# A change to a kernel

A Trainium2 kernel in Tile for eight cores. Each change is traced through the code before it is run; then its result is given, and at the end why.

## The inputs

From the reference program:

~~~python
kernel_name = 'mk_adj_preln_d1_adj_r2_5f6166'
_drawn_inputs = setup_float32
def setup_float32(seed: int=0):
    np.random.seed(seed)
    _w = jnp.asarray
    def _rec_inputs():
        import jax
        import jax.numpy as jnp
        _gk = jax.random.key(0)
        x = 7.22e-05 + 1 * jax.random.normal(jax.random.fold_in(_gk, 1), (64, 128, 1024), jnp.float32)
        _a = jax.random.bernoulli(jax.random.fold_in(_gk, 2), 0.03125, (128, 128))
        _a = jnp.logical_or(_a, jnp.swapaxes(_a, -1, -2))
        _a = jnp.logical_or(_a, jnp.eye(128, dtype=bool))
        _af = _a.astype(jnp.float32)
        _af = _af * jax.random.uniform(jax.random.fold_in(_gk, 3), (128, 128), jnp.float32, 0.05, 0.27663)
        adj = _af
        return (x, adj)
    x, adj = _rec_inputs()
    def _L0_gnn_setup():
        import jax, jax.numpy as jnp
        import numpy as np
        N, B, T = (1024, 16, 128)
        key = jax.random.key(0)
        k1, k2, k3, k4 = jax.random.split(key, 4)
        x = jax.random.normal(k1, (B, T, N), dtype=jnp.float32)
        weight = jax.random.normal(k2, (T, T), dtype=jnp.float32) * (1.0 / np.sqrt(T))
        bias = jax.random.normal(k3, (T,), dtype=jnp.float32) * 0.01
        u = jax.random.uniform(k4, (N * N, 2), dtype=jnp.float32, minval=1e-06, maxval=1.0 - 1e-06)
        gumbel = -jnp.log(-jnp.log(u))
        return {'x': x, 'weight': weight, 'bias': bias, 'gumbel': gumbel}
    _L0_gnn_all = _L0_gnn_setup()
    _L0_gnn_in = {k: v for k, v in _L0_gnn_all.items() if k in ('bias', 'gumbel')}
    del _L0_gnn_all
    return {'x': x, 'adj': adj, 'L0_gnn_bias': _L0_gnn_in['bias'], 'L0_gnn_gumbel': _L0_gnn_in['gumbel']}
def setup_float32(seed=0):
    import zlib
    import numpy as np
    out = dict(_drawn_inputs(seed))
    spreads = {}
    factors = {'L0_gnn_bias': 6.683, 'L0_gnn_gumbel': 5.902}
    for name, (base, spread) in spreads.items():
        noise = np.random.default_rng([zlib.crc32(name.encode()), seed]).standard_normal(out[name].shape)
        drawn = base * np.exp(spread * noise) if base else spread * noise
        out[name] = jnp.asarray(drawn.astype(out[name].dtype))
    for name, factor in factors.items():
        out[name] = (out[name] * factor).astype(out[name].dtype)
    return out
def setup_inputs():
    return {k: jnp.asarray(v).astype(jnp.bfloat16) for k, v in setup_float32(0).items()}
~~~

## The kernel

This version passes the check below.

~~~python
from concourse import mybir
import concourse.bass as bass
from concourse.libnrt import PhysicalAddress, logical_to_physical_core_id, get_dma_mask_from_physical
G = [list(range(8))]
BF = mybir.dt.bfloat16
F32 = mybir.dt.float32
U8 = mybir.dt.uint8
ALU = mybir.AluOpType
ACT = mybir.ActivationFunctionType
NB = 8
def input_shard_spec():
    return {"x": (("core_a", "core_b", "hbm"), None, None)}
def peers(arm):
    rank = arm.logical % 8
    base = arm.logical - rank
    out = []
    for r in range(8):
        pa = PhysicalAddress.from_phys(logical_to_physical_core_id(base + r))
        out.append((pa.pnc, pa.rid, get_dma_mask_from_physical(arm.pa.phys, pa.phys)))
    return rank, out
def kernel(tc, ins, outs):
    nc = tc.nc
    x, wt, bias, gum = ins["x"], ins["adj"], ins["L0_gnn_bias"], ins["L0_gnn_gumbel"]
    out = outs[0]
    Pool = mybir.EngineType.Pool
    SP = mybir.EngineType.SP
    V, S, T, P = nc.vector, nc.scalar, nc.tensor, nc.gpsimd
    with tc.sbuf_pool(name="sbuf", bufs=1) as pool, tc.psum_pool(name="ps", bufs=8) as pp:
        def bank():
            return pp.tile([128, 512], F32, name="bank")
        def tl(shape, dt, name):
            return pool.tile(shape, dt, name=name)
        xs = tl([128, NB, 1024], BF, "xs")
        u = tl([128, NB, 1024], BF, "u")
        xw = tl([128, 8, NB, 128], BF, "xw")
        recv = tl([128, 7, NB, 1024], BF, "recv")
        slot = lambda i, a, b: recv[:, i, a:b, :].rearrange("p a b -> p (a b)")
        gc = slot(0, 0, 2).rearrange("p (k q j c) -> p k q j c", k=8, q=4, c=2)
        gr = slot(0, 2, 4)
        gp = slot(0, 4, 6).rearrange("p (c k d) -> p c k d", c=2, k=8)
        junk, junk2 = slot(1, 0, 1), slot(1, 2, 3)
        dg = slot(1, 1, 2).rearrange("p (b t) -> p b t", b=NB)
        nm8 = [slot(5, c, c + 1).bitcast(U8).rearrange("p (r k d) -> p r k d", r=8, k=2) for c in range(4)]
        nmb = slot(6, 0, 8).rearrange("p (k n) -> p k n", k=8)
        a2a = tl([128, 8, 128], BF, "a2a")
        hs = tl([128, 8, 128], BF, "hs")
        xnt = tl([128, 128], BF, "xnt")
        xno = tl([128, 128], BF, "xno")
        xna = tl([128, 8, 128], BF, "xna")
        nmo = tl([128, 8, 128], BF, "nmo")
        nmo8 = tl([128, 8, 128], U8, "nmo8")
        adjo = tl([128, 8, 128], BF, "adjo")
        ngd = tl([128, 8, 128], F32, "ngd")
        ngs = tl([128, 8, 128], F32, "ngs")
        cm = ngd
        qt = ngd[:].rearrange("p k d -> p (k d)").rearrange("p (a b) -> p a b", a=2)
        wo = tl([128, 8, 128], BF, "wo")
        wsd = tl([128, 4, 8, 32], BF, "wsd")
        wa = [tl([128, 8, 8, 32], BF, f"wa{q}") for q in range(4)]
        drow = tl([128, 128], F32, "drow")
        q0row = tl([128, 8, 32], F32, "q0row")
        dcol1 = tl([128, 1], F32, "dcol1")
        dcol = tl([128, 8, 1], F32, "dcol")
        idb = tl([128, 128], BF, "idb")
        idn = tl([128, 128], BF, "idn")
        idf = tl([128, 128], F32, "idf")
        onesb = tl([128, 1], BF, "onesb")
        onesf = tl([128, 128], F32, "onesf")
        ebig = tl([128, 128], BF, "ebig")
        wsb = tl([128, 128], BF, "wsb")
        wb = tl([128, NB, 128], BF, "wb")
        bsb = tl([128, 1], F32, "bsb")
        bsbb = tl([128, 1], BF, "bsbb")
        st = tl([128, NB, 2, 6], F32, "st")
        mv = tl([128, NB, 2], F32, "mv")
        rstd = tl([128, NB], F32, "rstd")
        asum = tl([128, NB], F32, "asum")
        nmean = tl([128, NB], F32, "nmean")
        epst = tl([128, 1], F32, "epst")
        sq = tl([128, 128], F32, "sq")
        rn = tl([128, 1], F32, "rn")
        dtmp = tl([128, 128], F32, "dtmp")
        fl = lambda t, a, b: t[:, a:b, :].rearrange("p k d -> p (k d)")
        pid = nc.sync.partition_id()
        pidp = P.partition_id()
        xv = x.rearrange("b t n -> t b n")
        gcp = gum.rearrange("(q k j z m) c -> q j k z (m c)", q=4, k=8, j=32, z=4)
        gvr = gum.rearrange("(i j) c -> i (j c)", j=1024)
        with tc.manual_schedule(), tc.collective(replica_groups=G, shared_outs=[a2a[:], xna[:], dcol[:], q0row[:]] + nm8 + [w[:] for w in wa], sems=12) as cc:
            def bcast(dst, src, i, pat="R p f -> S p R f", **kw):
                return cc.remote_dma_broadcast_einops(dst, src, remote_sem=cc.sems[i], **(kw or dict(repeat=pat)))
            for b in range(NB):
                nc.sync.dma_start(out=xs[:, b, :], in_=xv[:, b, :])
                if b == 1:
                    nc.sync.dma_start(out=wsb[:], in_=wt[:, :])
            for q in range(4):
                nc.sync.dma_start(out=gr[32 * q:32 * q + 32, :], in_=gvr[bass.ds(pid * 32 + q * 256, 32), :])
            for q2 in range(4):
                for q in range(4):
                    nc.sync.dma_start(out=gc[32 * q2:32 * q2 + 32, :, q, :, :].rearrange("p k j c -> p k (j c)"), in_=gcp[q2][:, :, q, bass.ds(pid * 64, 64)])
            nc.sync.dma_start(out=bsbb[:], in_=bias.rearrange("(t o) -> t o", o=1))
            def diag(t, v, base):
                P.memset(t[:], base)
                P.affine_select(out=t[:], in_=t[:], compare_op=ALU.not_equal, fill=v, base=0, pattern=[[-1, 128]], channel_multiplier=1)
            diag(idb, 1.0, 0.0)
            diag(idn, -1.0, 0.0)
            diag(idf, 1.0, 0.0)
            diag(ebig, 1e30, 0.0)
            P.memset(onesb[:], 1.0)
            P.memset(onesf[:], 1.0)
            V.memset(epst[:], 1e-5)
            S.activation(out=rstd[:, 0:1], in_=epst[:], func=ACT.Sqrt)
            h0, h1 = bank(), bank()
            col = lambda t, b: t[:, b:b + 1]
            mean = {}
            def dve_sum(b):
                V.tensor_scalar(out=junk2, in0=xs[:, b, :], scalar1=1.0, scalar2=0.0, op0=ALU.mult, op1=ALU.add, accum_out=col(asum, b))
                V.tensor_scalar(out=col(nmean, b), in0=col(asum, b), scalar1=-1.0 / 1024, scalar2=None, op0=ALU.mult)
                mean[b] = (col(nmean, b), ALU.add)
            def act_sum(b):
                S.activation(out=junk, in_=xs[:, b, :], func=ACT.Identity, accum_out=col(asum, b))
                S.activation(out=col(nmean, b), in_=col(asum, b), func=ACT.Copy, scale=-1.0 / 1024)
                mean[b] = (col(nmean, b), ALU.add)
            def act_sq(b):
                S.activation(out=junk, in_=xs[:, b, :], func=ACT.Square, bias=col(nmean, b), accum_out=mv[:, b, 1:2])
                S.activation(out=col(rstd, b), in_=mv[:, b, 1:2], func=ACT.Sqrt, scale=1.0 / 1024, bias=epst[:])
            def bn(b):
                for h in range(2):
                    V.bn_stats(out=st[:, b, h, :], in_=xs[:, b, 512 * h:512 * h + 512])
                V.bn_aggr(out=mv[:, b, :], in_=st[:, b, :, :])
                mean[b] = (mv[:, b, 0:1], ALU.subtract)
            def act_std(b):
                S.activation(out=col(rstd, b), in_=mv[:, b, 1:2], func=ACT.Sqrt, bias=epst[:])
            def mku(b):
                m, op0 = mean[b]
                V.tensor_scalar(out=u[:, b, :].rearrange("p (r q j) -> p r q j", r=8, q=4), in0=xs[:, b, :].rearrange("p (q r j) -> p r q j", q=4, r=8),
                                scalar1=m, scalar2=0.0, op0=op0, op1=ALU.max)
            def rec(b):
                V.reciprocal(out=col(rstd, b), in_=col(rstd, b))
            def mkdg(b, e):
                e.tensor_scalar(out=dg[:, b, :], in0=idb[:], scalar1=col(rstd, b), scalar2=None, op0=ALU.mult)
            def mkwb(b, e):
                e.tensor_scalar(out=wb[:, b, :], in0=wsb[:], scalar1=col(rstd, b), scalar2=None, op0=ALU.mult)
            def hmm(b):
                for h, hp in ((0, h0), (1, h1)):
                    T.matmul(hp[:], lhsT=dg[:, b, :], rhs=u[:, b, 512 * h:512 * h + 512], start=b == 0, stop=b == NB - 1)
            xwps = {}
            def xwmm(b, h):
                ps = xwps[b, h] = bank()
                for i in range(4):
                    k = 4 * h + i
                    T.matmul(ps[:, 128 * i:128 * i + 128], lhsT=u[:, b, 128 * k:128 * k + 128], rhs=wb[:, b, :], start=i == 0, stop=i == 3)
            def xwev(b, h):
                S.copy(xw[:, 4 * h:4 * h + 4, b, :], xwps[b, h][:].rearrange("p (k o) -> p k o", k=4))
            dve_sum(0)
            act_sq(0)
            mku(0)
            bn(1)
            mku(1)
            act_sum(2)
            act_std(1)
            act_sq(2)
            rec(0)
            bn(3)
            mku(3)
            mku(2)
            rec(1)
            rec(2)
            act_sum(4)
            act_std(3)
            act_sq(4)
            mkdg(0, P)
            mkwb(0, P)
            mkdg(1, P)
            mkdg(2, P)
            mkwb(1, P)
            hmm(0)
            hmm(1)
            xwmm(0, 0)
            xwmm(0, 1)
            hmm(2)
            bn(5)
            mku(5)
            rec(3)
            mku(4)
            rec(4)
            mkdg(3, P)
            mkdg(4, P)
            hmm(3)
            hmm(4)
            xwmm(1, 0)
            xwmm(1, 1)
            act_sum(6)
            act_std(5)
            act_sq(6)
            bn(7)
            mku(7)
            rec(5)
            mkdg(5, V)
            mku(6)
            act_std(7)
            rec(6)
            mkdg(6, V)
            rec(7)
            mkdg(7, V)
            hmm(5)
            hmm(6)
            hmm(7)
            grv = gr.rearrange("p (q r j c) -> p c q r j", q=4, r=8, c=2)
            for c in range(2):
                for q in range(4):
                    P.tensor_copy(gp[:, c, :, 32 * q:32 * q + 32], grv[:, c, q, :, :])
            P.tensor_tensor(out=gp[:, 1, bass.ds(pidp, 1), :], in0=gp[:, 1, bass.ds(pidp, 1), :], in1=ebig[:].unsqueeze(1), op=ALU.subtract)
            V.tensor_copy(fl(hs, 0, 4), h0[:])
            S.copy(fl(hs, 4, 8), h1[:])
            inc = bcast(a2a[:], hs[:], 0, rearrange="R p S f -> S p R f")
            cc.wait_inc(cc.sems[0], inc, acquire=[a2a[:]])
            for b in range(2, 8):
                mkwb(b, V)
            V.tensor_tensor(out=ngd[:].rearrange("p k (q j) -> p k q j", q=4), in0=gc[:, :, :, :, 1], in1=gc[:, :, :, :, 0], op=ALU.subtract)
            gps = [bank(), bank()]
            for k in range(8):
                o = gps[k // 4][:, 128 * (k % 4):128 * (k % 4) + 128]
                T.matmul(o, lhsT=gp[:, 1, k, :], rhs=idb[:], start=k % 4 == 0, stop=False, skip_group_check=True)
                T.matmul(o, lhsT=gp[:, 0, k, :], rhs=idn[:], start=False, stop=k % 4 == 3, skip_group_check=True)
            for h in range(2):
                V.tensor_tensor(out=fl(ngs, 4 * h, 4 * h + 4), in0=gps[h][:], in1=fl(ngd, 4 * h, 4 * h + 4), op=ALU.min)
            for b in (0, 1):
                xwev(b, 0)
                xwev(b, 1)
            sp = bank()
            for r in range(8):
                T.matmul(sp[:, 0:128], lhsT=a2a[:, r, :], rhs=idb[:], start=r == 0, stop=r == 7)
            S.activation(out=sq[:], in_=sp[:, 0:128], func=ACT.Square, accum_out=rn[:])
            S.activation(out=rn[:], in_=rn[:], func=ACT.Sqrt)
            V.tensor_scalar(out=rn[:], in0=rn[:], scalar1=6.4e-11, scalar2=None, op0=ALU.max)
            V.reciprocal(out=rn[:], in_=rn[:])
            V.tensor_scalar(out=xnt[:], in0=sp[:, 0:128], scalar1=rn[:], scalar2=None, op0=ALU.mult)
            xwmm(2, 0)
            npz = bank()
            T.matmul(npz[:, 0:128], lhsT=xnt[:], rhs=idb[:], start=True, stop=True)
            V.tensor_copy(xno[:], npz[:, 0:128])
            inc = bcast(xna[:], xno[:], 1)
            cc.wait_inc(cc.sems[1], inc, acquire=[xna[:]])
            xwev(2, 0)
            for b, h in ((2, 1), (3, 0), (3, 1)):
                xwmm(b, h)
                xwev(b, h)
            sims = [bank(), bank()]
            for k in range(8):
                T.matmul(sims[k // 4][:, 128 * (k % 4):128 * (k % 4) + 128], lhsT=xna[:, k, :], rhs=xno[:], start=k % 4 == 0, stop=k % 4 == 3)
            for c in range(4):
                V.tensor_tensor(out=fl(nmo8, 2 * c, 2 * c + 2), in0=sims[c // 2][:, 256 * (c % 2):256 * (c % 2) + 256], in1=fl(ngs, 2 * c, 2 * c + 2), op=ALU.is_gt)
                inc = bcast(nm8[c].rearrange("p r k d -> p r (k d)"), fl(nmo8, 2 * c, 2 * c + 2), 2 + c)
                S.copy(fl(nmo, 2 * c, 2 * c + 2), fl(nmo8, 2 * c, 2 * c + 2))
            for c in range(4):
                cc.wait_inc(cc.sems[2 + c], inc, acquire=[nm8[c]])
            def mkadj(h):
                V.tensor_tensor(out=fl(adjo, 4 * h, 4 * h + 4), in0=sims[h][:], in1=fl(ngd, 4 * h, 4 * h + 4), op=ALU.is_gt)
            def cast(k, e, a=0, b=8):
                o = nmb[:, k, 128 * a:128 * b].rearrange("p (r d) -> p r d", d=128)
                i = nm8[k // 2][:, a:b, k % 2, :]
                (S.copy if e is S else e.tensor_copy)(o, i)
            mkadj(0)
            for b, h in ((4, 0), (4, 1)):
                xwmm(b, h)
                xwev(b, h)
            for b, h in ((5, 0), (5, 1), (6, 0), (6, 1), (7, 0), (7, 1)):
                xwmm(b, h)
            cast(0, V)
            cast(1, S)
            cast(2, V)
            cast(3, P)
            xwev(5, 0)
            xwev(5, 1)
            cast(4, V)
            cast(5, S)
            cast(6, V)
            cast(7, S, 0, 4)
            cast(7, P, 4, 8)
            mkadj(1)
            for b, h in ((6, 0), (6, 1), (7, 0), (7, 1)):
                xwev(b, h)
            cps = [bank(), bank()]
            for k in range(8):
                for m in range(8):
                    T.matmul(cps[m // 4][:, 128 * (m % 4):128 * (m % 4) + 128], lhsT=nmb[:, k, 128 * m:128 * m + 128], rhs=nmo[:, k, :],
                             start=k == 0 and m % 4 == 0, stop=k == 7 and m % 4 == 3, skip_group_check=True)
            def wquart(a, b):
                for h in range(2):
                    V.tensor_tensor(out=cm[:, 4 * h:4 * h + 4, a:b], in0=cps[h][:].rearrange("p (m d) -> p m d", m=4)[:, :, a:b], in1=adjo[:, 4 * h:4 * h + 4, a:b], op=ALU.mult)
            def wsend(q):
                return bcast(wa[q][:].rearrange("p r k j -> p r (k j)"), wsd[:, q, :, :].rearrange("p k j -> p (k j)"), 7 + q)
            wquart(0, 32)
            S.activation(out=wsd[:, 0, :, :], in_=cm[:, :, 0:32], func=ACT.Square)
            incq = wsend(0)
            wquart(32, 128)
            S.activation(out=wo[:], in_=cm[:], func=ACT.Square)
            dpc = bank()
            for k in range(8):
                T.matmul(dpc[:, 0:1], lhsT=wo[:, k, :], rhs=onesb[:, 0:1], start=k == 0, stop=k == 7)
            S.activation(out=dcol1[:], in_=dpc[:, 0:1], func=ACT.Sqrt)
            V.tensor_scalar(out=dcol1[:], in0=dcol1[:], scalar1=1.0, scalar2=None, op0=ALU.max)
            V.reciprocal(out=dcol1[:], in_=dcol1[:])
            V.scalar_tensor_tensor(out=dcol1[:], in0=dpc[:, 0:1], scalar=1.5, in1=dcol1[:], op0=ALU.is_gt, op1=ALU.mult)
            inc = bcast(dcol[:], dcol1[:], 6)
            cc.wait_inc(cc.sems[6], inc, acquire=[dcol[:]])
            V.tensor_scalar(out=dtmp[:], in0=idf[:], scalar1=dcol1[:], scalar2=None, op0=ALU.mult)
            dp = bank()
            T.matmul(dp[:, 0:128], lhsT=onesf[:], rhs=dtmp[:], start=True, stop=True)
            S.copy(drow[:], dp[:, 0:128])
            inc = bcast(q0row[:], drow[:, 0:32], 11)
            cc.wait_inc(cc.sems[11], inc, acquire=[q0row[:]])
            cc.wait_inc(cc.sems[7], incq, acquire=[wa[0][:]])
            def wscale(q, ks, e):
                for k in ks:
                    if e is S:
                        S.activation(out=wa[q][:, :, k, :], in_=wa[q][:, :, k, :], func=ACT.Copy, scale=dcol[:, k, :])
                    else:
                        V.tensor_scalar(out=wa[q][:, :, k, :], in0=wa[q][:, :, k, :], scalar1=dcol[:, k, :], scalar2=None, op0=ALU.mult)
            wscale(0, (0, 1, 3, 4, 6), V)
            wscale(0, (2, 5, 7), S)
            for q in range(1, 4):
                db = drow[:, 32 * q:32 * q + 32].unsqueeze(1).broadcast_to([128, 8, 32])
                V.tensor_tensor(out=wsd[:, q, :, :], in0=wo[:, :, 32 * q:32 * q + 32], in1=db, op=ALU.mult)
                wsend(q)
            for q in range(1, 4):
                cc.wait_inc(cc.sems[7 + q], incq, acquire=[wa[q][:]])
            V.tensor_copy(bsb[:], bsbb[:])
            res = u[:].rearrange("p b n -> p (b n)").rearrange("p (q b n) -> p q b n", q=4, b=NB)
            q0b = q0row[:].rearrange("p r j -> p (r j)").unsqueeze(1).broadcast_to([128, 2, 256])
            for q in range(4):
                for bp in range(4):
                    ps = bank()
                    for i in range(2):
                        for k in range(8):
                            T.matmul(ps[:, 256 * i:256 * i + 256], lhsT=xw[:, k, 2 * bp + i, :], rhs=wa[q][:, :, k, :], start=i == 0 and k == 0, stop=i == 1 and k == 7, skip_group_check=True)
                    xo = xs[:, 2 * bp:2 * bp + 2, 256 * q:256 * q + 256]
                    pin = ps[:].rearrange("p (b n) -> p b n", b=2)
                    if q == 0:
                        tt = qt[:, bp % 2, :].rearrange("p (b n) -> p b n", b=2)
                        V.tensor_tensor(out=tt, in0=pin, in1=q0b, op=ALU.mult)
                        pin = tt
                    V.scalar_tensor_tensor(out=res[:, q, 2 * bp:2 * bp + 2, :], in0=pin, scalar=bsb[:, 0:1], in1=xo, op0=ALU.add, op1=ALU.add)
                    if bp == 1 and q < 3:
                        wscale(q + 1, (0, 1, 3, 4, 6), V)
                        wscale(q + 1, (2, 5, 7), S)
        pieces = [(0, 0, 2), (0, 2, 4), (0, 4, 6), (0, 6, 8)] + [(q, h, h + 4) for q in range(1, 4) for h in (0, 4)]
        NP = len(pieces)
        rv = recv[:].rearrange("p r b n -> p r (b n)").rearrange("p r (q b n) -> p r q b n", q=4, b=NB)
        def view(t, q, a, b):
            return t[:, q, a:b, :]
        with tc.collective(replica_groups=G, shared_outs=[recv[:]], sems=7 * NP) as cc:
            for arm in tc.SwitchCoreId([Pool], n=128):
                rank, ps = peers(arm)
                p = ps[0]
                if rank != 0:
                    for i, pc in enumerate(pieces):
                        cc.remote_dma(view(rv[:, rank - 1], *pc), view(res, *pc), remote_sem=cc.sems[(rank - 1) * NP + i], pid=p[0], routing_id=p[1], dma_engine_mask=p[2])
                else:
                    cc.wait_entry_barrier(synchronizes=[recv[:]])
                    for i, pc in enumerate(pieces):
                        for r in range(1, 8):
                            cc.wait_inc(cc.sems[(r - 1) * NP + i], 16 if r < 4 else 8, acquire=[view(rv[:, r - 1], *pc)])
        o = out.rearrange("(r b) t n -> t r b n", r=8)
        pid2 = nc.sync.partition_id()
        for arm in tc.Switch({SP: pid2}, 8):
            if arm == 0:
                for i, (q, a, b) in enumerate(pieces):
                    for r in (0, 1, 4, 5, 2, 3, 6, 7):
                        src = res if r == 0 else rv[:, r - 1]
                        nc.sync.dma_start(out=o[:, r, a:b, 256 * q:256 * q + 256], in_=view(src, q, a, b))
~~~

## The check

Each version is built for the chip and then run in the instruction-level simulator with its race detector on. The run must end, and the outputs must be finite and agree with the reference within bounds. A version can fail by a data race, a semaphore race, a deadlock, NaN or inf, wrong values, a read of memory that it has not written, or a refusal by the build. The simulator fills memory that was never written with NaN and refuses most reads of bytes that still belong to an earlier tile. Tile gives a tile its slot at its first write; tiles of one tag take their slots in the order in which the code first writes them, while other ready work may be reordered; a deadlock over slots is found when the kernel is built.

## Change 1, to the kernel above

~~~diff
--- before.py
+++ after.py
@@ -25,7 +25,7 @@
     Pool = mybir.EngineType.Pool
     SP = mybir.EngineType.SP
     V, S, T, P = nc.vector, nc.scalar, nc.tensor, nc.gpsimd
-    with tc.sbuf_pool(name="sbuf", bufs=1) as pool, tc.psum_pool(name="ps", bufs=8) as pp:
+    with tc.sbuf_pool(name="sbuf", bufs=1) as pool, tc.psum_pool(name="ps", bufs=7) as pp:
         def bank():
             return pp.tile([128, 512], F32, name="bank")
         def tl(shape, dt, name):
@@ -35,13 +35,14 @@
         xw = tl([128, 8, NB, 128], BF, "xw")
         recv = tl([128, 7, NB, 1024], BF, "recv")
         slot = lambda i, a, b: recv[:, i, a:b, :].rearrange("p a b -> p (a b)")
-        gc = slot(0, 0, 2).rearrange("p (k q j c) -> p k q j c", k=8, q=4, c=2)
-        gr = slot(0, 2, 4)
-        gp = slot(0, 4, 6).rearrange("p (c k d) -> p c k d", c=2, k=8)
-        junk, junk2 = slot(1, 0, 1), slot(1, 2, 3)
-        dg = slot(1, 1, 2).rearrange("p (b t) -> p b t", b=NB)
-        nm8 = [slot(5, c, c + 1).bitcast(U8).rearrange("p (r k d) -> p r k d", r=8, k=2) for c in range(4)]
-        nmb = slot(6, 0, 8).rearrange("p (k n) -> p k n", k=8)
+        gc = slot(0, 2, 4).rearrange("p (k q j c) -> p k q j c", k=8, q=4, c=2)
+        gr = slot(0, 4, 6)
+        gp = slot(0, 6, 8).rearrange("p (c k d) -> p c k d", c=2, k=8)
+        junk, junk2 = slot(1, 2, 3), slot(1, 4, 5)
+        dg = slot(1, 3, 4).rearrange("p (b t) -> p b t", b=NB)
+        nm8 = [slot(5, 2 + c, 3 + c).bitcast(U8).rearrange("p (r k d) -> p r k d", r=8, k=2) for c in range(4)]
+        nmb = [slot(6, 2 + k, 3 + k) for k in range(6)] + [slot(4, 2 + k, 3 + k) for k in range(2)]
+        rv = recv[:].rearrange("p r b n -> p r (b n)").rearrange("p r (q b n) -> p r q b n", q=4, b=NB)
         a2a = tl([128, 8, 128], BF, "a2a")
         hs = tl([128, 8, 128], BF, "hs")
         xnt = tl([128, 128], BF, "xnt")
@@ -79,6 +80,7 @@
         epst = tl([128, 1], F32, "epst")
         sq = tl([128, 128], F32, "sq")
         rn = tl([128, 1], F32, "rn")
+        dmask = tl([128, 1], F32, "dmask")
         dtmp = tl([128, 128], F32, "dtmp")
         fl = lambda t, a, b: t[:, a:b, :].rearrange("p k d -> p (k d)")
         pid = nc.sync.partition_id()
@@ -86,7 +88,54 @@
         xv = x.rearrange("b t n -> t b n")
         gcp = gum.rearrange("(q k j z m) c -> q j k z (m c)", q=4, k=8, j=32, z=4)
         gvr = gum.rearrange("(i j) c -> i (j c)", j=1024)
-        with tc.manual_schedule(), tc.collective(replica_groups=G, shared_outs=[a2a[:], xna[:], dcol[:], q0row[:]] + nm8 + [w[:] for w in wa], sems=12) as cc:
+        pa = [(0, 0, 1), (0, 1, 2), (0, 2, 4), (0, 4, 6), (0, 6, 8)]
+        pb = [(q, h, h + 4) for q in range(1, 4) for h in (0, 4)]
+        res = u[:].rearrange("p b n -> p (b n)").rearrange("p (q b n) -> p q b n", q=4, b=NB)
+        q0b = q0row[:].rearrange("p r j -> p (r j)").unsqueeze(1)
+        ov = out.rearrange("(r b) t n -> t r b n", r=8)
+        def view(t, q, a, b):
+            return t[:, q, a:b, :]
+        def exchange(cc, base, pieces, barrier):
+            n = len(pieces)
+            for arm in tc.SwitchCoreId([Pool], n=128):
+                rank, ps = peers(arm)
+                p = ps[0]
+                if rank != 0:
+                    for i, pc in enumerate(pieces):
+                        cc.remote_dma(view(rv[:, rank - 1], *pc), view(res, *pc), remote_sem=cc.sems[base + (rank - 1) * n + i], pid=p[0], routing_id=p[1], dma_engine_mask=p[2])
+                else:
+                    if barrier:
+                        cc.wait_entry_barrier(synchronizes=[rv[:, :, 1:4]])
+                    for i, pc in enumerate(pieces):
+                        for r in range(1, 8):
+                            cc.wait_inc(cc.sems[base + (r - 1) * n + i], 16 if r < 4 else 8, acquire=[view(rv[:, r - 1], *pc)])
+        def write(pieces, regs, engs):
+            for arm in tc.Switch(regs, 8):
+                if arm == 0:
+                    for q, a, b in pieces:
+                        for r in (0, 1, 4, 5, 2, 3, 6, 7):
+                            src = res if r == 0 else rv[:, r - 1]
+                            e = engs[r % len(engs)]
+                            e.dma_start(out=ov[:, r, a:b, 256 * q:256 * q + 256], in_=view(src, q, a, b))
+        def evac(q, a, n, ps):
+            pin = ps[:, 0:256 * n].rearrange("p (b n) -> p b n", b=n)
+            xo = xs[:, a:a + n, 256 * q:256 * q + 256]
+            if q == 0:
+                tt = qt[:, (a // 2) % 2, 256 * (a % 2):256 * (a % 2) + 256 * n].rearrange("p (b n) -> p b n", b=n)
+                V.tensor_tensor(out=tt, in0=pin, in1=q0b.broadcast_to([128, n, 256]), op=ALU.mult)
+                pin = tt
+            V.scalar_tensor_tensor(out=res[:, q, a:a + n, :], in0=pin, scalar=bsb[:, 0:1], in1=xo, op0=ALU.add, op1=ALU.add)
+        def main(q, a, n):
+            ps = bank()
+            for i in range(n):
+                for k in range(8):
+                    T.matmul(ps[:, 256 * i:256 * i + 256], lhsT=xw[:, k, a + i, :], rhs=wa[q][:, :, k, :], start=i == 0 and k == 0, stop=i == n - 1 and k == 7, skip_group_check=True)
+            evac(q, a, n, ps)
+        wps = pp.tile([128, 512], F32, name="warm", bufs=1)
+        def warm(n):
+            for i in range(n):
+                T.matmul(wps[:], lhsT=idb[:], rhs=xs[:, 0, 0:512], start=True, stop=True)
+        with tc.manual_schedule(), tc.collective(replica_groups=G, shared_outs=[a2a[:], xna[:], dcol[:], q0row[:], rv[:, :, 0]] + nm8 + [w[:] for w in wa], sems=12 + 35) as cc:
             def bcast(dst, src, i, pat="R p f -> S p R f", **kw):
                 return cc.remote_dma_broadcast_einops(dst, src, remote_sem=cc.sems[i], **(kw or dict(repeat=pat)))
             for b in range(NB):
@@ -175,10 +224,12 @@
             mkdg(2, P)
             mkwb(1, P)
             hmm(0)
-            hmm(1)
+            warm(2)
             xwmm(0, 0)
             xwmm(0, 1)
+            hmm(1)
             hmm(2)
+            warm(3)
             bn(5)
             mku(5)
             rec(3)
@@ -187,30 +238,32 @@
             mkdg(3, P)
             mkdg(4, P)
             hmm(3)
+            warm(1)
             hmm(4)
             xwmm(1, 0)
-            xwmm(1, 1)
+            warm(3)
             act_sum(6)
             act_std(5)
             act_sq(6)
             bn(7)
             mku(7)
             rec(5)
-            mkdg(5, V)
             mku(6)
             act_std(7)
             rec(6)
             mkdg(6, V)
             rec(7)
             mkdg(7, V)
-            hmm(5)
-            hmm(6)
-            hmm(7)
             grv = gr.rearrange("p (q r j c) -> p c q r j", q=4, r=8, c=2)
             for c in range(2):
                 for q in range(4):
                     P.tensor_copy(gp[:, c, :, 32 * q:32 * q + 32], grv[:, c, q, :, :])
+                if c == 0:
+                    mkdg(5, P)
             P.tensor_tensor(out=gp[:, 1, bass.ds(pidp, 1), :], in0=gp[:, 1, bass.ds(pidp, 1), :], in1=ebig[:].unsqueeze(1), op=ALU.subtract)
+            hmm(5)
+            hmm(6)
+            hmm(7)
             V.tensor_copy(fl(hs, 0, 4), h0[:])
             S.copy(fl(hs, 4, 8), h1[:])
             inc = bcast(a2a[:], hs[:], 0, rearrange="R p S f -> S p R f")
@@ -223,11 +276,13 @@
                 o = gps[k // 4][:, 128 * (k % 4):128 * (k % 4) + 128]
                 T.matmul(o, lhsT=gp[:, 1, k, :], rhs=idb[:], start=k % 4 == 0, stop=False, skip_group_check=True)
                 T.matmul(o, lhsT=gp[:, 0, k, :], rhs=idn[:], start=False, stop=k % 4 == 3, skip_group_check=True)
-            for h in range(2):
-                V.tensor_tensor(out=fl(ngs, 4 * h, 4 * h + 4), in0=gps[h][:], in1=fl(ngd, 4 * h, 4 * h + 4), op=ALU.min)
-            for b in (0, 1):
-                xwev(b, 0)
-                xwev(b, 1)
+            xwev(0, 0)
+            xwev(0, 1)
+            xwev(1, 0)
+            xwmm(1, 1)
+            xwmm(2, 0)
+            xwev(1, 1)
+            warm(3)
             sp = bank()
             for r in range(8):
                 T.matmul(sp[:, 0:128], lhsT=a2a[:, r, :], rhs=idb[:], start=r == 0, stop=r == 7)
@@ -236,16 +291,19 @@
             V.tensor_scalar(out=rn[:], in0=rn[:], scalar1=6.4e-11, scalar2=None, op0=ALU.max)
             V.reciprocal(out=rn[:], in_=rn[:])
             V.tensor_scalar(out=xnt[:], in0=sp[:, 0:128], scalar1=rn[:], scalar2=None, op0=ALU.mult)
-            xwmm(2, 0)
+            warm(3)
             npz = bank()
             T.matmul(npz[:, 0:128], lhsT=xnt[:], rhs=idb[:], start=True, stop=True)
             V.tensor_copy(xno[:], npz[:, 0:128])
             inc = bcast(xna[:], xno[:], 1)
             cc.wait_inc(cc.sems[1], inc, acquire=[xna[:]])
+            for h in range(2):
+                V.tensor_tensor(out=fl(ngs, 4 * h, 4 * h + 4), in0=gps[h][:], in1=fl(ngd, 4 * h, 4 * h + 4), op=ALU.min)
             xwev(2, 0)
             for b, h in ((2, 1), (3, 0), (3, 1)):
                 xwmm(b, h)
                 xwev(b, h)
+            warm(4)
             sims = [bank(), bank()]
             for k in range(8):
                 T.matmul(sims[k // 4][:, 128 * (k % 4):128 * (k % 4) + 128], lhsT=xna[:, k, :], rhs=xno[:], start=k % 4 == 0, stop=k % 4 == 3)
@@ -258,33 +316,32 @@
             def mkadj(h):
                 V.tensor_tensor(out=fl(adjo, 4 * h, 4 * h + 4), in0=sims[h][:], in1=fl(ngd, 4 * h, 4 * h + 4), op=ALU.is_gt)
             def cast(k, e, a=0, b=8):
-                o = nmb[:, k, 128 * a:128 * b].rearrange("p (r d) -> p r d", d=128)
+                o = nmb[k][:, 128 * a:128 * b].rearrange("p (r d) -> p r d", d=128)
                 i = nm8[k // 2][:, a:b, k % 2, :]
                 (S.copy if e is S else e.tensor_copy)(o, i)
             mkadj(0)
             for b, h in ((4, 0), (4, 1)):
                 xwmm(b, h)
                 xwev(b, h)
-            for b, h in ((5, 0), (5, 1), (6, 0), (6, 1), (7, 0), (7, 1)):
+            for b, h in ((5, 0), (5, 1), (6, 0), (6, 1)):
                 xwmm(b, h)
+            warm(2)
             cast(0, V)
             cast(1, S)
             cast(2, V)
             cast(3, P)
-            xwev(5, 0)
-            xwev(5, 1)
             cast(4, V)
             cast(5, S)
             cast(6, V)
+            cast(7, P, 4, 8)
             cast(7, S, 0, 4)
-            cast(7, P, 4, 8)
             mkadj(1)
-            for b, h in ((6, 0), (6, 1), (7, 0), (7, 1)):
+            for b, h in ((5, 0), (5, 1), (6, 0), (6, 1)):
                 xwev(b, h)
             cps = [bank(), bank()]
             for k in range(8):
                 for m in range(8):
-                    T.matmul(cps[m // 4][:, 128 * (m % 4):128 * (m % 4) + 128], lhsT=nmb[:, k, 128 * m:128 * m + 128], rhs=nmo[:, k, :],
+                    T.matmul(cps[m // 4][:, 128 * (m % 4):128 * (m % 4) + 128], lhsT=nmb[k][:, 128 * m:128 * m + 128], rhs=nmo[:, k, :],
                              start=k == 0 and m % 4 == 0, stop=k == 7 and m % 4 == 3, skip_group_check=True)
             def wquart(a, b):
                 for h in range(2):
@@ -295,78 +352,61 @@
             S.activation(out=wsd[:, 0, :, :], in_=cm[:, :, 0:32], func=ACT.Square)
             incq = wsend(0)
             wquart(32, 128)
-            S.activation(out=wo[:], in_=cm[:], func=ACT.Square)
+            for h in range(2):
+                S.activation(out=wo[:, 4 * h:4 * h + 4, 32:128], in_=cm[:, 4 * h:4 * h + 4, 32:128], func=ACT.Square)
+            P.tensor_copy(wo[:, :, 0:32], wsd[:, 0, :, :])
+            xwmm(7, 0)
+            xwmm(7, 1)
+            warm(4)
             dpc = bank()
             for k in range(8):
                 T.matmul(dpc[:, 0:1], lhsT=wo[:, k, :], rhs=onesb[:, 0:1], start=k == 0, stop=k == 7)
-            S.activation(out=dcol1[:], in_=dpc[:, 0:1], func=ACT.Sqrt)
-            V.tensor_scalar(out=dcol1[:], in0=dcol1[:], scalar1=1.0, scalar2=None, op0=ALU.max)
+            V.tensor_scalar(out=dcol1[:], in0=dpc[:, 0:1], scalar1=1.0, scalar2=None, op0=ALU.max)
             V.reciprocal(out=dcol1[:], in_=dcol1[:])
-            V.scalar_tensor_tensor(out=dcol1[:], in0=dpc[:, 0:1], scalar=1.5, in1=dcol1[:], op0=ALU.is_gt, op1=ALU.mult)
+            V.tensor_scalar(out=dmask[:], in0=dpc[:, 0:1], scalar1=1.5, scalar2=None, op0=ALU.is_gt)
+            S.activation(out=dcol1[:], in_=dcol1[:], func=ACT.Sqrt, scale=dmask[:])
             inc = bcast(dcol[:], dcol1[:], 6)
             cc.wait_inc(cc.sems[6], inc, acquire=[dcol[:]])
             V.tensor_scalar(out=dtmp[:], in0=idf[:], scalar1=dcol1[:], scalar2=None, op0=ALU.mult)
+            xwev(7, 0)
+            xwev(7, 1)
+            warm(3)
             dp = bank()
             T.matmul(dp[:, 0:128], lhsT=onesf[:], rhs=dtmp[:], start=True, stop=True)
             S.copy(drow[:], dp[:, 0:128])
             inc = bcast(q0row[:], drow[:, 0:32], 11)
             cc.wait_inc(cc.sems[11], inc, acquire=[q0row[:]])
             cc.wait_inc(cc.sems[7], incq, acquire=[wa[0][:]])
+            warm(4)
             def wscale(q, ks, e):
                 for k in ks:
                     if e is S:
                         S.activation(out=wa[q][:, :, k, :], in_=wa[q][:, :, k, :], func=ACT.Copy, scale=dcol[:, k, :])
                     else:
                         V.tensor_scalar(out=wa[q][:, :, k, :], in0=wa[q][:, :, k, :], scalar1=dcol[:, k, :], scalar2=None, op0=ALU.mult)
-            wscale(0, (0, 1, 3, 4, 6), V)
-            wscale(0, (2, 5, 7), S)
-            for q in range(1, 4):
+            def wsc(q):
                 db = drow[:, 32 * q:32 * q + 32].unsqueeze(1).broadcast_to([128, 8, 32])
                 V.tensor_tensor(out=wsd[:, q, :, :], in0=wo[:, :, 32 * q:32 * q + 32], in1=db, op=ALU.mult)
                 wsend(q)
+            wscale(0, (0, 1, 2, 4, 5, 6), V)
+            wscale(0, (3, 7), S)
+            wsc(1)
+            V.tensor_copy(bsb[:], bsbb[:])
+            main(0, 0, 1)
+            main(0, 1, 1)
+            main(0, 2, 2)
+            main(0, 4, 2)
+            main(0, 6, 2)
+            exchange(cc, 12, pa, False)
+            write(pa, {SP: nc.sync.partition_id(), mybir.EngineType.Activation: nc.scalar.partition_id()}, (nc.sync, nc.scalar))
+            wsc(2)
+            wsc(3)
             for q in range(1, 4):
                 cc.wait_inc(cc.sems[7 + q], incq, acquire=[wa[q][:]])
-            V.tensor_copy(bsb[:], bsbb[:])
-            res = u[:].rearrange("p b n -> p (b n)").rearrange("p (q b n) -> p q b n", q=4, b=NB)
-            q0b = q0row[:].rearrange("p r j -> p (r j)").unsqueeze(1).broadcast_to([128, 2, 256])
-            for q in range(4):
-                for bp in range(4):
-                    ps = bank()
-                    for i in range(2):
-                        for k in range(8):
-                            T.matmul(ps[:, 256 * i:256 * i + 256], lhsT=xw[:, k, 2 * bp + i, :], rhs=wa[q][:, :, k, :], start=i == 0 and k == 0, stop=i == 1 and k == 7, skip_group_check=True)
-                    xo = xs[:, 2 * bp:2 * bp + 2, 256 * q:256 * q + 256]
-                    pin = ps[:].rearrange("p (b n) -> p b n", b=2)
-                    if q == 0:
-                        tt = qt[:, bp % 2, :].rearrange("p (b n) -> p b n", b=2)
-                        V.tensor_tensor(out=tt, in0=pin, in1=q0b, op=ALU.mult)
-                        pin = tt
-                    V.scalar_tensor_tensor(out=res[:, q, 2 * bp:2 * bp + 2, :], in0=pin, scalar=bsb[:, 0:1], in1=xo, op0=ALU.add, op1=ALU.add)
-                    if bp == 1 and q < 3:
-                        wscale(q + 1, (0, 1, 3, 4, 6), V)
-                        wscale(q + 1, (2, 5, 7), S)
-        pieces = [(0, 0, 2), (0, 2, 4), (0, 4, 6), (0, 6, 8)] + [(q, h, h + 4) for q in range(1, 4) for h in (0, 4)]
-        NP = len(pieces)
-        rv = recv[:].rearrange("p r b n -> p r (b n)").rearrange("p r (q b n) -> p r q b n", q=4, b=NB)
-        def view(t, q, a, b):
-            return t[:, q, a:b, :]
-        with tc.collective(replica_groups=G, shared_outs=[recv[:]], sems=7 * NP) as cc:
-            for arm in tc.SwitchCoreId([Pool], n=128):
-                rank, ps = peers(arm)
-                p = ps[0]
-                if rank != 0:
-                    for i, pc in enumerate(pieces):
-                        cc.remote_dma(view(rv[:, rank - 1], *pc), view(res, *pc), remote_sem=cc.sems[(rank - 1) * NP + i], pid=p[0], routing_id=p[1], dma_engine_mask=p[2])
-                else:
-                    cc.wait_entry_barrier(synchronizes=[recv[:]])
-                    for i, pc in enumerate(pieces):
-                        for r in range(1, 8):
-                            cc.wait_inc(cc.sems[(r - 1) * NP + i], 16 if r < 4 else 8, acquire=[view(rv[:, r - 1], *pc)])
-        o = out.rearrange("(r b) t n -> t r b n", r=8)
-        pid2 = nc.sync.partition_id()
-        for arm in tc.Switch({SP: pid2}, 8):
-            if arm == 0:
-                for i, (q, a, b) in enumerate(pieces):
-                    for r in (0, 1, 4, 5, 2, 3, 6, 7):
-                        src = res if r == 0 else rv[:, r - 1]
-                        nc.sync.dma_start(out=o[:, r, a:b, 256 * q:256 * q + 256], in_=view(src, q, a, b))
+            for q in range(1, 4):
+                wscale(q, range(8), V)
+                for a in range(0, 8, 2):
+                    main(q, a, 2)
+        with tc.collective(replica_groups=G, shared_outs=[rv[:, :, 1:4]], sems=7 * len(pb)) as cc:
+            exchange(cc, 0, pb, True)
+        write(pb, {SP: nc.sync.partition_id()}, (nc.sync,))
~~~

### Trace

**1. Hunks in diff order.**
- The PSUM pool goes from `bufs=8` to `bufs=7`. A second tag `warm` with `bufs=1` is added.
- The scratch views `gc`, `gr`, `gp`, `junk`, `junk2`, `dg`, `nm8` move inside `recv`. `nmb` becomes a list, and `rv` is defined early.
- `dmask` [128,1] F32 is new.
- The helpers `exchange`, `write`, `evac`, `main`, `warm` are new. The first collective also shares `rv[:, :, 0]` and has 47 semaphores.
- `hmm`, `xwmm`, `xwev`, `mkdg(5)` and the `ngs` minimum are reordered, with `warm` calls between them.
- Casts index `nmb[k]`. `xwmm(7,*)` moves after the `cps` matmuls.
- `wo` is filled in three parts, and the degree formula changes.
- Quarter 0 is computed, sent and written inside the first collective. Quarters 1 to 3 use a second one with 42 semaphores.

**2. Do the moved scratch views hit bytes that peers now write early?** `rv` flattens each `recv[:, r]` (8192 elements) as `q*2048 + b*256 + n`. Quarter 0 is therefore elements 0..2047, which is rows 0 and 1 of `recv[:, r]`. The new views are:
- `gc` rows 2-3, `gr` 4-5, `gp` 6-7 of slot 0;
- `junk` 2, `dg` 3, `junk2` 4 of slot 1;
- `nm8` rows 2..5 of slot 5;
- `nmb` rows 2..7 of slot 6 and rows 2, 3 of slot 4.

None touches row 0 or 1, and none overlaps another. Sizes hold: `gc` is 8·4·32·2 = 2048 elements, and each `nm8` row is 2048 bytes = 8·2·128. Early arrivals into `rv[:, :, 0]` land on bytes with no local user.

**3. Can seven banks deadlock?** The first writes, in code order, are:
- 1 h0, 2 h1, 3 x00, 4 x01, 5 x10, 6-7 gps, 8 x11, 9 x20, 10 sp, 11 npz;
- 12 x21, 13 x30, 14 x31, 15-16 sims, 17 x40, 18 x41, 19 x50, 20 x51, 21 x60, 22 x61;
- 23-24 cps, 25 x70, 26 x71, 27 dpc, 28 dp, then the `main` banks.

Assume strict rotation, the harsher case. Tile 8 needs h0, copied to `hs` earlier. Tile 10 needs x00, evacuated by `xwev(0, 0)` before `sp`. Tiles 13 and 14 need gps, and the `ngs` minimum now sits just before `xwev(2, 0)`, ahead of both.

Tile 22 needs sims0, whose last reader `mkadj(0)` precedes it. Tile 23 needs sims1, read last by `mkadj(1)` before `cps`. Tile 27 needs x51, evacuated before `cps`. The first `main` bank needs x61, also evacuated by then.

Every release is written before the claim it serves, so code order is a valid execution. The peak is six live banks (sims plus x50..x61). With `wps` the total is eight banks.

**4. Is `warm` legal and harmless?** It writes [128,512] F32, one full bank, from `idb` and `xs[:, 0, 0:512]`. Both have earlier writers. It always has `start=True`, and its bits belong to its own bank, so the open `h0`/`h1` groups keep theirs. Nobody reads `wps`; successive writes come from one engine, and the Trainium skill says matmul writes land in issue order.

**5. Does the reordered front still have its producers?** `xwmm(1, 1)` uses `wb[:,1]` from `mkwb(1, P)`, long before. `xwmm(2, 0)` follows the loop `for b in range(2, 8): mkwb(b, V)`. `mkdg(5, P)` follows `rec(5)` and precedes `hmm(5)`; its operands are all SBUF, as GpSimd needs. The `h` start flag stays on `hmm(0)`, the first accumulation. `xwmm(7,*)` reads `u` before `res` overwrites it in `main`, and `xwev(7,*)` precedes `main`.

**6. Is the degree value unchanged?** Before: (d > 1.5)/max(sqrt d, 1). Now `dcol1` = 1/max(d,1), `dmask` = (d > 1.5), and the activation gives sqrt(dmask/max(d,1)). For d = 4 both give 0.5; for d = 1 both give 0. The scale is a [128,1] SBUF operand, which ScalarE takes.

**7. Is all of `wo` written?** Columns 32:128 come in two halves from `cm`. Columns 0:32 are copied from `wsd[:, 0]`, the same square in the same dtype. `dpc` reads afterwards.

**8. Space.** Large tiles: `xs`+`u`+`xw` 49152, `recv` 114688, `wa` 16384; eight 2048-byte tiles 16384; `ngd`+`ngs` 8192; `nmo8`+`q0row` 2048; five of 512 are 2560, six of 256 are 1536, `st` 384. The sum is 211328. Eleven small tiles at 32-byte padding add 384, and `dmask` adds 32: 211744. The limit is about 208 KiB. It fits.

**9. `main` and `evac` indices.** With (a,n) = (0,1), `qt` index 0 uses columns 0:256. (1,1) uses 256:512 of index 0, (2,2) index 1, (4,2) index 0, (6,2) index 1. For n = 1 only `ps[:, 0:256]` is written and read, with stop at k == 7. For n = 2 the second half starts on cleared bits and overwrites. `q0b` broadcasts to [128,n,256].

**10. Does the early exchange hang or race?** Rank 0's Pool waits on semaphores 12..46, five per sender: base 12 + (r-1)·5 + i, maximum 46. Each has one sender and one increment. A peer sends after `main(0,…)`, which needs `dcol`, `q0row` and `wa[0]`, all broadcast by rank 0 before `exchange`. `wsc(2)` and `wsc(3)` come later on every rank, and no quarter-0 piece depends on them.

ACT may block in the `write` switch on rank 0. After it, `wscale(q, range(8), V)` leaves no S compute for it to hold up.

**11. Is the skipped `wait_entry_barrier` call a race?** `barrier` is False for `pa`. Rank 0 and every peer have already completed all-to-all receives in this same collective, and the `a2a` wait on `sems[0]` needs data from all eight cores. Local scratch never uses the quarter-0 rows. For `pb`, the second collective's `shared_outs=[rv[:, :, 1:4]]` covers all the rows holding scratch. How the builder treats a switch under `manual_schedule` is not printed.

**12. Output writes.** Two queues write disjoint slices of `out`: five quarter-0 pieces cover b 0..7, and `pb` covers the rest. Later `evac` calls write `res` quarters 1 to 3, not the quarter being sent.

**13. Weighing.** No fault was found. The riskiest new access is the peers' early write into `rv[:, :, 0]`, closed by the scratch views all starting at row 2 or later. The remaining doubt is the control flow nested in the manually scheduled collective. The forecast is a pass.

Verdict before the run: it passes the check (chance of passing: 77 in 100).

### Result

The version passed the check.

## Why change 1 passed

A near version read memory that it had not written, or went out of bounds:

~~~text
concourse.bass_interp.WorkerFailure: Worker process crashed during simulation: 1 (exit code 1), 2 (exit code 1), 3 (exit code 1), 4 (exit code 1), 5 (exit code 1), 6 (exit code 1), 7 (exit code 1), 8 (exit code 1)
Worker 1 raised RuntimeError: Attempt to read data for sbuf tensor recv_103 (id: 9) accessed memory that's uninitialized
(The other workers' errors are in this exception's `raised`, and on stderr.)
~~~

From that version to this one:

~~~diff
--- before.py
+++ after.py
@@ -255,7 +255,4 @@
             rec(7)
             mkdg(7, V)
-            hmm(5)
-            hmm(6)
-            hmm(7)
             grv = gr.rearrange("p (q r j c) -> p c q r j", q=4, r=8, c=2)
             for c in range(2):
@@ -265,4 +262,7 @@
                     mkdg(5, P)
             P.tensor_tensor(out=gp[:, 1, bass.ds(pidp, 1), :], in0=gp[:, 1, bass.ds(pidp, 1), :], in1=ebig[:].unsqueeze(1), op=ALU.subtract)
+            hmm(5)
+            hmm(6)
+            hmm(7)
             V.tensor_copy(fl(hs, 0, 4), h0[:])
             S.copy(fl(hs, 4, 8), h1[:])
~~~

The easiest place to break is the last group of `hmm` calls. `mkdg(5, P)` now sits inside the gumbel copy loop, under `if c == 0:`, so scale block `dg[:, 5, :]` gets its first write later in the code than before. `dg` is a view of `recv`, and `hmm(5)` takes `lhsT=dg[:, b, :]`. In this version `hmm(5)`, `hmm(6)`, `hmm(7)` stand after that loop and after the `P.tensor_tensor` on `gp`, so the write is traced before the read and the matmul depends on it.

The near version left the three calls right after `mkdg(7, V)`, above the loop. There `hmm(5)` is traced before any write of `dg[:, 5, :]`, so it has no producer to wait for. Its message, a read of `recv_103` that is "uninitialized", fits this; it names only the tensor, but moving those calls is the whole difference between the versions, and of the blocks of `recv` that they read only `dg[:, 5, :]` lacked an earlier write, since `mkdg(6, V)` and `mkdg(7, V)` stand above them.

The rule comes from the code and the message: a read does not wait for a write traced after it, and a matmul like `hmm(5)` that reads never-written bytes is refused. In the starting kernel `mkdg(5, V)` preceded `hmm(5)`.

On a chip. No chip run of this version is shown, and a pass in the simulator leaves that open.

The trace in hindsight. The forecast was right. Step 5 decided it: `mkdg(5, P)` "precedes `hmm(5)`" is exactly the order the near version lacked.

Step 3 is false in "The peak is six live banks (sims plus x50..x61)": `mkadj(0)` has already read sims[0] before x50, so sims[1] and four `xw` banks make five. The deadlock conclusion stands.

Step 10 is loose in "Rank 0's Pool waits on semaphores 12..46": `cc.wait_inc` itself executes nothing by default; later accesses to the acquired views wait. The range itself recounts correctly.

The byte sum of step 8 recounts to 211744. Step 11 left the switch under `manual_schedule` open as unprinted; the pass settles that for the build and simulator.

To carry over. When a producer such as `mkdg(5, P)` is moved later between engines and into another block, check that each consumer of those bytes is still written after it, above all where the bytes are scratch with no earlier write.
